# A change to a kernel

A Trainium2 kernel in raw Bass. Each change is traced through the code before it is run; then its result is given, and at the end why.

## The inputs

The reference program's inputs, by name, type and shape:

~~~text
x: float32 [32, 112, 256]
ctx_768: float32 [32, 375, 192]
L0_xattn_Wq: float32 [256, 512]
L0_xattn_Wk: float32 [192, 512]
L0_xattn_Wv: float32 [192, 512]
L0_xattn_Wout: float32 [512, 256]
L0_xattn_bout: float32 [256]
L0_ffn_Wr: float32 [256, 8]
L0_ffn_rb: float32 [8]
L0_ffn_W1: float32 [8, 256, 512]
L0_ffn_W2: float32 [8, 512, 256]
L0_ffn_W3: float32 [8, 256, 512]
L0_ffn_Ws1: float32 [256, 512]
L0_ffn_Ws2: float32 [512, 256]
L0_ffn_Ws3: float32 [256, 512]
~~~

## The kernel

This version passes the check below. Parts that the changes do not touch are left out, as marked.

~~~python
from contextlib import ExitStack
import concourse.bass as bass
from concourse import mybir
F32 = mybir.dt.float32
F32R = mybir.dt.float32r
U32 = mybir.dt.uint32
ALU = mybir.AluOpType
ACT = mybir.ActivationFunctionType
AX = mybir.AxisListType
EPS = 1e-5
def wait(eng, sem, count):
    if not isinstance(count, int) or count > 0:
        eng.wait_ge(sem, count)
UNIT_BANKS = 3
PROLOGUE = ["c0", "c1", "k0", "k1", "k2", "k3", "v0", "xt0", "xt1", "v1", "q0", "v2"]
EVEN = [(["c0"], []), (["c1"], ["q1"]), (["k0"], []), (["k1"], ["k2"]), (["v0"], []), (["k3"], ["wout"]), (["v1"], []), (["v2"], ["xt0", "xt1"])]
ODD = [(["c0"], []), (["c1"], []), (["k0"], []), (["k1"], ["k2"]), (["v0"], []), (["k3"], ["wout"]), (["q0"], []), (["v1"], ["v2"])]
# ... lines 18 to 33 left out
        before = len(PROLOGUE) - 1
# ... lines 35 to 53 left out
def build(nc, x, ctx, Wq, Wk, Wv, Wout, bout, Wr, rb, W1, W2, W3, Ws1, Ws2, Ws3, out):
    B, N, D = x.shape
    _, M, C = ctx.shape
    INNER = Wq.shape[1]
    HEADS, DH = 8, INNER // 8
    E, _, H = W1.shape
    TOKENS = B * N
    KR = 125
    KT = M // KR
    ME = M + 1
# ... lines 64 to 66 left out
    assert KT * KR == M and CT == 64 and DH == 64 and D == 256 and B % 2 == 0
    QSCALE = DH ** -0.5
# ... lines 69 to 78 left out
    x1_dram = nc.dram_tensor("x1_scratch", (TOKENS, D), F32, kind="Internal").ap()
    top = ExitStack()
    sb = lambda name, shape, dt=F32, at=top: at.enter_context(nc.sbuf_tensor(name, shape, dt))
    sem = lambda name: top.enter_context(nc.semaphore(name))
    with top:
# ... lines 84 to 97 left out
        weights_in = [None, sem("weights_in1"), sem("weights_in2")]
        bout_in = sem("bout_in")
        x1_stored = [sem("x1_stored0"), sem("x1_stored1")]
        router_in = sem("router_in")
        sw_hi, sw_lo = sem("sw_hi"), sem("sw_lo")
        def load_expert(eng, w1, w3, w2, s):
            eng.dma_start(stage[:, 0:1024].rearrange("p (k n) -> p k n", k=2),
                          w1.rearrange("(k p) n -> p k n", p=128)).then_inc(s, 16)
            eng.dma_start(stage[:, 1024:2048].rearrange("p (k n) -> p k n", k=2),
                          w3.rearrange("(k p) n -> p k n", p=128)).then_inc(s, 16)
            eng.dma_start(stage[:, 2048:3072].rearrange("p (k n) -> p k n", k=4),
# ... lines 109 to 111 left out
def attention(nc, g):
    (x, ctx, Wq, Wk, Wv, Wout, bout, Ws1, Ws2, Ws3) = (g[k] for k in "x ctx Wq Wk Wv Wout bout Ws1 Ws2 Ws3".split())
    (N, D, M, ME, INNER, HEADS, DH, KR, KT, CT, PAIRS, N2, QSCALE) = (
        g[k] for k in "N D M ME INNER HEADS DH KR KT CT PAIRS N2 QSCALE".split())
# ... lines 116 to 123 left out
    sem = lambda name: own.enter_context(nc.semaphore(name))
    with own:
        wq_hi, wq_lo = sb("wq_hi", [128, 2, INNER], F32R), sb("wq_lo", [128, 2, INNER], F32R)
        wk_hi, wk_lo = sb("wk_hi", [128, 2, INNER], F32R), sb("wk_lo", [128, 2, INNER], F32R)
        wv_hi, wv_lo = sb("wv_hi", [128, 2, INNER], F32R), sb("wv_lo", [128, 2, INNER], F32R)
        wo_hi, wo_lo = sb("wo_hi", [128, 4, D], F32R), sb("wo_lo", [128, 4, D], F32R)
        bout_sb = sb("bout_sb", [N, D])
        x_in = sb("x_in", [N, 2, D])
        xn = sb("xn", [N, 2, D])
        stats = sb("stats", [N, 2, 6])
        mean_var = sb("mean_var", [N, 2, 2])
        var_eps = sb("var_eps", [N, 2])
        minus_half, eps = sb("minus_half", [N, 2]), sb("eps", [N, 2])
        rstd = sb("rstd", [N, 2])
        xT_hi, xT_lo = sb("xT_hi", [128, 2, N2], F32R), sb("xT_lo", [128, 2, N2], F32R)
        ctx_in = [sb(f"ctx_in{i}", [KR, KT, 256]) for i in range(2)]
        cT_hi, cT_lo = sb("cT_hi", [128, ME], F32R), sb("cT_lo", [128, ME], F32R)
        cT_tail = sb("cT_tail", [128, ME], F32R)
        q_hi, q_lo = sb("q_hi", [128, HEADS, 2, N], F32R), sb("q_lo", [128, HEADS, 2, N], F32R)
        k_hi = [sb(f"k_hi{i}", [128, 4, ME], F32R) for i in range(2)]
        k_lo = [sb(f"k_lo{i}", [128, 4, ME], F32R) for i in range(2)]
        v_hi = [sb(f"v_hi{i}", [KR, KT, INNER], F32R) for i in range(2)]
        v_lo = [sb(f"v_lo{i}", [KR, KT, INNER], F32R) for i in range(2)]
        probs = sb("probs", [N, 4, M])
        neg_max, row_sum, inv_sum = sb("neg_max", [N, 16]), sb("row_sum", [N, 16]), sb("inv_sum", [N, 16])
        pT_hi = sb("pT_hi", [KR, 2, KT, 2, N], F32R)
        pT_lo = sb("pT_lo", [KR, 2, KT, 2, N], F32R)
        oT_hi = [sb(f"oT_hi{i}", [128, 4, N], F32R) for i in range(2)]
        oT_lo = [sb(f"oT_lo{i}", [128, 4, N], F32R) for i in range(2)]
        x_res = [sb(f"x_res{i}", [N, D]) for i in range(2)]
        S_BANK, PT_BANK, O_BANK, U_BANK = bank[0:2], bank[2:4], bank[4], bank[5:8]
# ... lines 155 to 164 stand in the diff
        res_biased = sem("res_biased")
        scores_made, max_ready, exp_ready, inv_ready, probs_ready = (
            sem(n) for n in "scores_made max_ready exp_ready inv_ready probs_ready".split())
        first_loaded, first_stats, first_var, first_var_eps, first_rstd, first_normed = (
            sem("first_" + n) for n in "loaded stats var var_eps rstd normed".split())
        norm_consts2, wr_hi_ready, wr_ready = sem("norm_consts2"), sem("wr_hi_ready"), sem("wr_ready")
        pT_made, pT_hi_ready, pT_ready = sem("pT_made"), sem("pT_hi_ready"), sem("pT_ready")
        o_made, o_hi_ready, o_ready = sem("o_made"), sem("o_hi_ready"), sem("o_ready")
        AW = [("k", 0), ("k", 1), ("v", 0), ("v", 1), ("q", 0), ("q", 1), ("o", 0), ("o", 1)]
        AW_LOADS = {"k": 48, "v": 48, "q": 32, "o": 16}
        HI = {"q": wq_hi, "k": wk_hi, "v": wv_hi, "o": wo_hi}
        LO = {"q": wq_lo, "k": wk_lo, "v": wv_lo, "o": wo_lo}
        def piece(t, kind, i):
            return t[:, 2 * i:2 * i + 2, :] if kind == "o" else t[:, i, :]
# ... lines 179 to 184 stand in the diff
        def ps_q(ps, rows):
            return ps[rows, 0:2 * N2].rearrange("p (m b n) -> p m b n", m=2, b=2)
        def rounds(eng, body):
            body(0, False)
            with eng.Fori(1, PAIRS - 1) as p:
                body(p, False)
            body(PAIRS - 1, True)
        def ctx_rows(b):
            return ctx[bass.ds(b, 1), :, :].rearrange("o (t r) c -> r (o t) c", r=KR)
        def batch_of(b):
            return x[bass.ds(b, 1), :, :].rearrange("o r d -> (o r) d")
        def x_rows(b, n):
            return x[bass.ds(b, n), :, :].rearrange("b r d -> r b d")
        block = own.enter_context(nc.Block())
        @block.sync
        def _(sp):
            def load_ctx(b, i):
                rows = ctx_rows(b)
                sp.dma_start(ctx_in[i][:, :, 0:192], rows).then_inc(ctx_loaded[i], 16)
                sp.dma_start(ctx_in[i][:, :, 192:256], rows[:, :, 128:192]).then_inc(ctx_loaded[i], 16)
            def load_weight(w, n, kind, split_rows):
                sp.dma_start(stage[:, n * 512:(n + 1) * 512], w[0:128, :]).then_inc(aw_in[kind], 16)
                if split_rows:
                    sp.dma_start(stage[0:64, (n + 1) * 512:(n + 2) * 512], w[128:192, :]).then_inc(aw_in[kind], 16)
                    sp.dma_start(stage[64:128, (n + 1) * 512:(n + 2) * 512], w[128:192, :]).then_inc(aw_in[kind], 16)
                else:
                    sp.dma_start(stage[:, (n + 1) * 512:(n + 2) * 512], w[128:256, :]).then_inc(aw_in[kind], 16)
            load_ctx(0, 0)
            sp.dma_start(x_in[:], x_rows(0, 2)).then_inc(x_loaded, 16)
            load_weight(Wk, 0, "k", True)
            load_weight(Wv, 2, "v", True)
            load_weight(Wq, 4, "q", False)
            sp.dma_start(stage[:, 3072:4096].rearrange("p (k n) -> p k n", k=4),
                         Wout.rearrange("(k p) n -> p k n", p=128)).then_inc(aw_in["o"], 16)
            sp.dma_start(bout_sb[:], bout.rearrange("(o d) -> o d", o=1).to_broadcast([N, D])).then_inc(bout_in, 16)
            load_ctx(1, 1)
            sp.dma_start(wr[:], Wr.rearrange("(k p) e -> p k e", p=128)).then_inc(router_in, 16)
            sp.dma_start(rb_sb[:], rb.rearrange("(o e) -> o e", o=1).to_broadcast([128, E])).then_inc(router_in, 16)
            sp.dma_start(x_res[0][:], x[0]).then_inc(res_loaded[0], 16)
            sp.dma_start(x_res[1][:], x[1]).then_inc(res_loaded[1], 16)
            sp.wait_ge(xn_ready, 1)
            sp.dma_start(x_in[:], x_rows(2, 2)).then_inc(x_loaded, 16)
# ... lines 227 to 233 stand in the diff
                sp.dma_start(x1_dram[bass.ds(b * N, N), :], x1[i][:]).then_inc(x1_stored[i], 16)
            def body(p, last):
                first = isinstance(p, int) and p == 0
                two_more = not isinstance(p, int) or p + 2 < PAIRS
                if not last:
                    sp.wait_ge(unit_made, unit_count(p, False, last, "c1"))
                    load_ctx(2 * p + 3, 1)
                if not first:
                    store(2 * p - 1, 1, unit_count(p, False, last, "wout"))
                    sp.dma_start(x_res[1][:], batch_of(2 * p + 1)).then_inc(res_loaded[1], 16)
                if two_more:
                    sp.wait_ge(xn_ready, p + 2)
                    sp.dma_start(x_in[:], x_rows(2 * p + 4, 2)).then_inc(x_loaded, 16)
                    sp.wait_ge(unit_made, unit_count(p, True, last, "c1"))
                    load_ctx(2 * p + 4, 0)
                store(2 * p, 0, unit_count(p, True, last, "wout"))
                if not last:
                    sp.dma_start(x_res[0][:], batch_of(2 * p + 2)).then_inc(res_loaded[0], 16)
            body(0, False)
            with sp.Fori(1, PAIRS - 2) as p:
                body(p, False)
            body(PAIRS - 2, False)
            for i in range(2):
                sp.wait_ge(x1_stored[i], 16 * (PAIRS - 2))
            sp.dma_start(x1_first[:], x1_dram[0:CHUNK, :].rearrange("(t p) d -> p t d", p=128)).then_inc(first_loaded, 16)
            body(PAIRS - 1, True)
            sp.wait_ge(unit_done, unit_count(PAIRS - 1, True, True, "wout") + 1)
            sp.dma_start(x1_dram[(2 * PAIRS - 1) * N:2 * PAIRS * N, :], x1[1][:]).then_inc(x1_stored[1], 16)
            sp.wait_ge(sw_hi, PIECES)
            sp.wait_ge(sw_lo, PIECES)
            load_expert(sp, W1[0], W3[0], W2[0], weights_in[2])
        @block.gpsimd
        def _(pool):
            pool.memset(ident[:], 0.0).then_inc(ident_zero, 1)
            pool.memset(minus_half[:], -0.5).then_inc(norm_consts, 1)
            pool.memset(eps[:], EPS).then_inc(norm_consts, 1)
            pool.memset(minus_half2[:], -0.5).then_inc(norm_consts2, 1)
            pool.memset(eps2[:], EPS).then_inc(norm_consts2, 1)
            pool.wait_ge(ident_zero, 1)
            pool.affine_select(out=ident[:], in_=ident[:], compare_op=ALU.not_equal, fill=1.0, base=0,
                               pattern=[[-1, 128]], channel_multiplier=1).then_inc(ident_ready, 1)
            def rstd_of(n):
                pool.wait_ge(var_ready, n)
                pool.tensor_tensor(var_eps[:], mean_var[:, :, 1], eps[:], ALU.add).then_inc(var_eps_ready, 1)
                pool.wait_ge(var_eps_ready, n)
                pool.tensor_tensor(rstd[:], var_eps[:], minus_half[:], ALU.pow).then_inc(rstd_ready, 1)
            def add_bout(i, n):
                pool.wait_ge(res_loaded[i], 16 * n)
# ... lines 282 to 287 stand in the diff
            def body(p, last):
                for s in range(16):
                    pool.wait_ge(inv_ready, 16 * p + s + 1)
                    pool.tensor_tensor(probs[:, s % 4, :], probs[:, s % 4, :],
                                       inv_sum[:, s:s + 1].to_broadcast([N, M]), ALU.mult).then_inc(probs_ready, 1)
                    if s == 2 and not last:
                        rstd_of(p + 2)
                    if s == 5 and last:
                        pool.wait_ge(norm_consts2, 2)
                        pool.wait_ge(first_var, 1)
                        pool.tensor_tensor(var_eps2[:], mean_var2[:, :, 1], eps2[:], ALU.add).then_inc(first_var_eps, 1)
                        pool.wait_ge(first_var_eps, 1)
                        pool.tensor_tensor(rstd2[:], var_eps2[:], minus_half2[:], ALU.pow).then_inc(first_rstd, 1)
                    if s in (1, 9) and not (isinstance(p, int) and p == 0):
                        add_bout(s // 8, p + 1)
                if isinstance(p, int) and p == 0:
                    pool.wait_ge(weights_in[1], 48)
                    for j in range(PIECES):
                        cols = slice(j * 512, (j + 1) * 512)
                        pool.wait_ge(sw_hi, j + 1)
                        pool.tensor_tensor(w_lo1[:, cols], stage[:, cols], w_hi1[:, cols].bitcast(F32),
                                           ALU.subtract).then_inc(sw_lo, 1)
# ... lines 310 to 316 stand in the diff
            def unit(n_made, name, b, ps):
                act.wait_ge(unit_made, n_made)
                if name[0] == "x":
                    j = int(name[2])
                    act.activation(xT_hi[:, :, j * N:(j + 1) * N],
                                   ps[:, 0:2 * N].rearrange("p (k n) -> p k n", k=2), ACT.Copy).then_inc(unit_hi, 1)
                elif name[0] == "t":
                    act.activation(firstT_hi[:, int(name[1]), :], ps[:], ACT.Copy).then_inc(unit_hi, 1)
                elif name == "c0":
                    act.activation(cT_hi[:, 0:M], ps[:, 0:M], ACT.Copy).then_inc(unit_hi, 1)
                elif name == "c1":
                    act.activation(cT_tail[:, 0:M], ps[:, 0:M], ACT.Copy).then_inc(unit_hi, 1)
                elif name[0] == "q":
                    for half in range(2):
                        rows, heads = slice(64 * half, 64 * half + 64), heads_of(name, half)
                        last = act.activation(q_hi[rows, heads, :, :], ps_q(ps, rows), ACT.Copy)
                    last.then_inc(unit_hi, 1)
                elif name[0] == "k":
                    act.activation(k_hi[b][:, int(name[1]), :], ps[:, 0:ME], ACT.Copy).then_inc(unit_hi, 1)
# ... lines 336 to 341 stand in the diff
                bk = O_BANK
                act.activation(oT_hi[j // 4][0:64, j % 4, :], bk[0:64, 0:N], ACT.Copy)
                act.activation(oT_hi[j // 4][64:128, j % 4, :], bk[64:128, N:N2], ACT.Copy).then_inc(o_hi_ready, 1)
            def slot(p, last, s, lead):
                gh = 16 * p + s
                odd = s // 8
                first = isinstance(p, int) and p == 0
                if lead:
                    act.wait_ge(max_ready, gh + 1)
                    wait(act, pT_made, gh - 3)
                    act.activation(probs[:, s % 4, :], S_BANK[s % 2][0:N, 0:M], ACT.Exp, bias=neg_max[:, s:s + 1],
                                   accum_out=row_sum[:, s:s + 1]).then_inc(exp_ready, 1)
                early, late = slots_of(p, bool(odd), last)[s % 8] if lead else ([], [])
                def run(names):
                    for name in names:
                        if name != "wout":
                            unit(unit_count(p, bool(odd), last, name), name, 1 - odd,
                                 U_BANK[bank_of(p, bool(odd), last, name)])
                run(early)
                if not (first and s < 2) and s < 18:
                    t = s - 2
                    act.wait_ge(pT_made, gh - 1)
                    wait(act, o_made, 8 * p + t // 2 - 1)
                    act.activation(pT_hi[:, (t // 2) % 2, :, t % 2, :],
                                   PT_BANK[t % 2][0:KR, 0:KT * N].rearrange("p (t n) -> p t n", t=KT),
                                   ACT.Copy).then_inc(pT_hi_ready, 1)
                run(late)
                if s % 2 == 0 and not (first and s < 4):
                    o_part(8 * p + s // 2 - 2, (s // 2 - 2) % 8)
            def body(p, last):
                for s in range(16):
                    slot(p, last, s, True)
                if isinstance(p, int) and p == 0:
                    act.wait_ge(weights_in[1], 48)
                    for j in range(PIECES):
                        cols = slice(j * 512, (j + 1) * 512)
                        act.activation(w_hi1[:, cols], stage[:, cols], ACT.Copy).then_inc(sw_hi, 1)
                    act.wait_ge(router_in, 32)
                    act.activation(wr_hi[:], wr[:], ACT.Copy).then_inc(wr_hi_ready, 1)
            rounds(act, body)
            for s in range(16, 19):
                slot(PAIRS - 1, True, s, False)
        @block.vector
        def _(dve):
            def statistics(n):
                dve.wait_ge(x_loaded, 16 * n)
                dve.bn_stats(stats[:, 0, :], x_in[:, 0, :])
                dve.bn_stats(stats[:, 1, :], x_in[:, 1, :]).then_inc(stats_done, 1)
                dve.wait_ge(x_loaded, 16)
                dve.wait_ge(stats_done, n)
                dve.bn_aggr(mean_var[:, 0, :], stats[:, 0, :])
                dve.bn_aggr(mean_var[:, 1, :], stats[:, 1, :]).then_inc(var_ready, 1)
            def normed(n):
                dve.wait_ge(rstd_ready, n)
                dve.wait_ge(var_ready, n)
                for j in range(2):
                    last = dve.tensor_scalar(xn[:, j, :], x_in[:, j, :], mean_var[:, j, 0:1], rstd[:, j:j + 1],
                                             ALU.subtract, ALU.mult)
                last.then_inc(xn_ready, 1)
            def first_statistics():
                dve.wait_ge(first_loaded, 16)
                for t in range(TC):
                    last = dve.bn_stats(stats2[:, t, :], x1_first[:, t, :])
                last.then_inc(first_stats, 1)
                dve.wait_ge(first_stats, 1)
# ... lines 407 to 428 stand in the diff
                    cols = slice(int(name[2]) * N, (int(name[2]) + 1) * N)
                    dve.tensor_tensor(xT_lo[:, :, cols], ps[:, 0:2 * N].rearrange("p (k n) -> p k n", k=2),
                                      xT_hi[:, :, cols].bitcast(F32), ALU.subtract).then_inc(unit_done, 1)
                elif name[0] == "t":
                    dve.tensor_tensor(firstT_lo[:, int(name[1]), :], ps[:], firstT_hi[:, int(name[1]), :].bitcast(F32),
                                      ALU.subtract).then_inc(unit_done, 1)
                elif name == "c0":
                    dve.tensor_tensor(cT_lo[:, 0:M], ps[:, 0:M], cT_hi[:, 0:M].bitcast(F32), ALU.subtract).then_inc(unit_done, 1)
                elif name == "c1":
                    dve.tensor_tensor(cT_tail[64:128, 0:M], ps[64:128, 0:M], cT_tail[64:128, 0:M].bitcast(F32),
                                      ALU.subtract).then_inc(unit_done, 1)
                elif name[0] == "q":
                    for half in range(2):
                        rows, heads = slice(64 * half, 64 * half + 64), heads_of(name, half)
                        last = dve.tensor_tensor(q_lo[rows, heads, :, :], ps_q(ps, rows),
                                                 q_hi[rows, heads, :, :].bitcast(F32), ALU.subtract)
                    last.then_inc(unit_done, 1)
                elif name[0] == "k":
                    m = int(name[1])
                    dve.tensor_tensor(k_lo[b][:, m, :], ps[:, 0:ME], k_hi[b][:, m, :].bitcast(F32),
                                      ALU.subtract).then_inc(unit_done, 1)
                elif name[0] == "v":
                    t = int(name[1])
                    dve.tensor_tensor(v_lo[b][:, t, :], ps[0:KR, :], v_hi[b][:, t, :].bitcast(F32),
                                      ALU.subtract).then_inc(unit_done, 1)
            def residual(count, i, n_res, n_store, ps):
                dve.wait_ge(unit_made, count)
# ... lines 456 to 462 stand in the diff
                if name == "wout":
                    residual(unit_count(p, odd, last, name), 0 if odd else 1,
                             2 * p + 1 if odd else 2 * p, p if odd else p - 1, ps)
                else:
                    unit(split_count(p, odd, last, name), name, 0 if odd else 1, ps)
            def slot(p, last, s, lead):
                gh = 16 * p + s
                odd = bool(s // 8)
                first = isinstance(p, int) and p == 0
                if lead:
                    dve.wait_ge(scores_made, gh + 1)
                    dve.tensor_reduce(neg_max[:, s:s + 1], S_BANK[s % 2][0:N, 0:M], AX.X, ALU.max,
                                      negate=True).then_inc(max_ready, 1)
                if s == 0 and not first:
                    for name in ODD[7][1]:
                        run(p - 1, True, False, name)
                elif 0 < s <= 16 and not (last and s == 16):
                    was_odd = (s - 1) // 8 == 1
                    for name in slots_of(p, was_odd, last)[(s - 1) % 8][1]:
                        run(p, was_odd, last, name)
                if lead:
                    dve.wait_ge(exp_ready, gh + 1)
                    dve.reciprocal(inv_sum[:, s:s + 1], row_sum[:, s:s + 1]).then_inc(inv_ready, 1)
                if s % 2 == 1 and not (first and s < 5):
                    j = ((s - 1) // 2 - 2) % 8
                    dve.wait_ge(o_hi_ready, 8 * p + (s - 1) // 2 - 1)
                    dve.tensor_tensor(oT_lo[j // 4][0:64, j % 4, :], O_BANK[0:64, 0:N],
                                      oT_hi[j // 4][0:64, j % 4, :].bitcast(F32), ALU.subtract)
                    dve.tensor_tensor(oT_lo[j // 4][64:128, j % 4, :], O_BANK[64:128, N:N2],
                                      oT_hi[j // 4][64:128, j % 4, :].bitcast(F32), ALU.subtract).then_inc(o_ready, 1)
                for name in slots_of(p, odd, last)[s % 8][0] if lead else []:
                    run(p, odd, last, name)
                if not (first and s < 2) and s < 18:
                    t = s - 2
                    dve.wait_ge(pT_hi_ready, gh - 1)
                    dve.tensor_tensor(pT_lo[:, (t // 2) % 2, :, t % 2, :],
                                      PT_BANK[t % 2][0:KR, 0:KT * N].rearrange("p (t n) -> p t n", t=KT),
                                      pT_hi[:, (t // 2) % 2, :, t % 2, :].bitcast(F32),
                                      ALU.subtract).then_inc(pT_ready, 1)
                if s == 1 and lead and not last:
                    statistics(p + 2)
                if s == 4 and lead and not last:
                    normed(p + 2)
                if s == 3 and last:
                    first_statistics()
                if s == 7 and last:
                    dve.wait_ge(first_rstd, 1)
                    for t in range(TC):
                        mm = dve.tensor_scalar(xn2[:, t, :], x1_first[:, t, :], mean_var2[:, t, 0:1],
                                               rstd2[:, t:t + 1], ALU.subtract, ALU.mult)
                    mm.then_inc(first_normed, 1)
                if s == 12 and last:
                    dve.wait_ge(wr_hi_ready, 1)
                    dve.tensor_tensor(wr_lo[:], wr[:], wr_hi[:].bitcast(F32), ALU.subtract).then_inc(wr_ready, 1)
# ... lines 517 to 525 left out
        def _(pe):
            def product(o, pairs):
                for n, (lhsT, rhs) in enumerate(pairs):
                    mm = pe.matmul(o, lhsT, rhs, start=(n == 0), stop=(n == len(pairs) - 1))
                return mm
            def unit(count, name, b, ps):
# ... lines 532 to 539 left out
                        mm = pe.transpose(ps[:, t * 128:(t + 1) * 128], xn2[:, t, k * 128:(k + 1) * 128], ident[:])
                elif name[0] == "c":
                    c = int(name[1]) * 128
                    for t in range(KT):
                        mm = pe.transpose(ps[:, t * KR:(t + 1) * KR], ctx_in[b][:, t, c:c + 128], ident[0:KR, 0:KR])
                elif name[0] == "q":
                    for m in range(2):
                        cols = slice((2 * int(name[1]) + m) * 128, (2 * int(name[1]) + m + 1) * 128)
                        mm = product(ps[:, m * N2:(m + 1) * N2],
                                     [(w[:, k, cols], v[:, k, :]) for k in range(2)
                                      for w, v in ((wq_hi, xT_hi), (wq_hi, xT_lo), (wq_lo, xT_hi))])
                elif name[0] == "k":
                    cols = slice(int(name[1]) * 128, int(name[1]) * 128 + 128)
                    mm = product(ps[:, 0:ME], [(wk_hi[:, 0, cols], cT_hi[:]), (wk_hi[:, 0, cols], cT_lo[:]),
                                              (wk_lo[:, 0, cols], cT_hi[:]), (wk_hi[:, 1, cols], cT_tail[:]),
                                              (wk_lo[:, 1, cols], cT_tail[:])])
                elif name[0] == "v":
                    r = slice(int(name[1]) * KR, (int(name[1]) + 1) * KR)
                    mm = product(ps[0:KR, :], [(cT_hi[:, r], wv_hi[:, 0, :]), (cT_lo[:, r], wv_hi[:, 0, :]),
                                               (cT_hi[:, r], wv_lo[:, 0, :]), (cT_tail[:, r], wv_hi[:, 1, :]),
                                               (cT_tail[:, r], wv_lo[:, 1, :])])
                elif name == "wout":
                    mm = product(ps[0:N, 0:D], [(o[b][:, k, :], w[:, k, :]) for k in range(4)
                                                for o, w in ((oT_hi, wo_hi), (oT_lo, wo_hi), (oT_hi, wo_lo))])
                mm.then_inc(unit_made, 1)
            pe.wait_ge(ident_ready, 1)
            for n, name in enumerate(PROLOGUE):
                if name == "xt0":
                    pe.wait_ge(xn_ready, 1)
# ... lines 569 to 583 stand in the diff
                first = isinstance(p, int) and p == 0
                h = s % 8
                if lead:
                    if s in (0, 4):
                        pe.wait_ge(unit_done, kv_count(p, False, last, f"q{s // 4}"))
                    pe.wait_ge(unit_done, kv_count(p, odd, last, f"k{h // 2}"))
                    wait(pe, exp_ready, gh - 1)
                    i, m = int(odd), h // 2
                    product(S_BANK[s % 2][0:N, 0:ME], [(q_hi[:, h, i, :], k_hi[i][:, m, :]),
                                                      (q_hi[:, h, i, :], k_lo[i][:, m, :]),
                                                      (q_lo[:, h, i, :], k_hi[i][:, m, :])]).then_inc(scores_made, 1)
                early, late = slots_of(p, odd, last)[h] if lead else ([], [])
                def run(name):
                    count = unit_count(p, odd, last, name)
                    if name == "xt0":
                        pe.wait_ge(xn_ready, p + 2)
                    if name == "c0":
                        pe.wait_ge(ctx_loaded[0 if odd else 1], 32 * (p + 2 if odd else p + 1))
                    if name == "k0":
                        pe.wait_ge(unit_done, unit_count(p, odd, last, "c1"))
                    if name == "q0":
                        pe.wait_ge(unit_done, unit_count(p, False, last, "xt1"))
# ... lines 606 to 612 stand in the diff
                for name in early:
                    run(name)
                if not (first and s < 2) and s < 18:
                    t = s - 2
                    pe.wait_ge(probs_ready, gh - 1)
                    wait(pe, pT_ready, gh - 3)
                    for kt in range(KT):
                        mm = pe.transpose(PT_BANK[t % 2][0:KR, kt * N:(kt + 1) * N],
                                          probs[:, t % 4, kt * KR:(kt + 1) * KR], ident[0:N, 0:N])
                    mm.then_inc(pT_made, 1)
                for name in late:
                    run(name)
                if s % 2 == 0 and not (first and s < 4):
                    a = 8 * p + s // 2 - 2
                    j = (s // 2 - 2) % 8
                    i, m = j // 4, j % 4
                    pe.wait_ge(pT_ready, 2 * a + 2)
                    if m == 0:
                        pe.wait_ge(unit_done, kv_count(p, i == 1, last, "v2"))
                    wait(pe, o_ready, a)
                    vh, vl, cols = v_hi[i], v_lo[i], slice(m * 128, (m + 1) * 128)
                    pt = [t[:, j % 2, :, :, :].rearrange("p t e n -> p t (e n)") for t in (pT_hi, pT_lo)]
                    product(O_BANK[:, 0:N2],
                            [(v[:, kt, cols], w[:, kt, :]) for kt in range(KT)
                             for v, w in ((vh, pt[0]), (vh, pt[1]), (vl, pt[0]))]).then_inc(o_made, 1)
            def body(p, last):
                for s in range(16):
                    slot(p, last, s, True)
# ... lines 641 to 647 left out
def experts(nc, g):
# ... lines 649 to 659 left out
    sem = lambda name: own.enter_context(nc.semaphore(name))
    with own:
# ... lines 662 to 683 left out
        x1_loaded = [sem(f"x1_loaded{c}") for c in range(CHUNKS)]
        consts = sem("consts2")
        stats_done, var_ready, var_eps_ready, rstd_ready, xn_ready = (
            sem(n + "2") for n in "stats_done var_ready var_eps_ready rstd_ready xn_ready".split())
        xT_made, xT_hi_ready, xT_ready = sem("xT_made"), sem("xT_hi_ready"), sem("xT_ready")
        logits_made, logits_ready = sem("logits_made"), sem("logits_ready")
        route = sem("route")
        chosen_ready, chosen_exp = sem("chosen_ready"), sem("chosen_exp")
        a3_made, a1_made = sem("a3_made"), sem("a1_made")
        tanh_ready, gate_ready, hidden_ready = sem("tanh_ready"), sem("gate_ready"), sem("hidden_ready")
        h_hi_ready, h_ready = sem("h_hi_ready"), sem("h_ready")
        y_made, y_added = sem("y_made"), sem("y_added")
        piece_hi, piece_lo = sem("piece_hi"), sem("piece_lo")
        out_stored = sem("out_stored")
# ... lines 698 to 701 left out
        def routed(eng, step, between=None):
            def pair(i, last):
                for odd in range(2):
# ... lines 705 to 707 left out
                    with eng.Fori(0, 3) as j:
                        for k in range(2):
                            step(n + 2 * j + 1 + k, 2 * j + 1 + k, odd, e, 1 + k, True, last)
            with eng.Fori(0, LAST_PAIR) as i:
                pair(i, False)
            pair(LAST_PAIR, True)
        def tokens(c):
            if isinstance(c, int) and c == 0:
                return firstT_hi, firstT_lo, slice(0, CHUNK)
# ... lines 717 to 739 left out
        def _(pool):
# ... lines 741 to 743 left out
            def rstd_of(c):
                pool.wait_ge(var_ready, c)
                pool.tensor_scalar(var_eps[:], mean_var[:, :, 1], EPS, 1.0, ALU.add, ALU.mult).then_inc(var_eps_ready, 1)
                pool.wait_ge(var_eps_ready, c)
                pool.tensor_tensor(rstd[:], var_eps[:], minus_half[:], ALU.pow).then_inc(rstd_ready, 1)
            def lo_of_hidden(n, s):
                for m in range(MH):
                    pool.wait_ge(h_hi_ready, MH * n + m + 1)
                    pool.tensor_tensor(hT_lo[s][:, m, :], hidden[:, m % 2, :], hT_hi[s][:, m, :].bitcast(F32),
                                       ALU.subtract).then_inc(h_ready, 1)
            def lo_of_piece(n, j, buf):
                pool.wait_ge(piece_hi, PIECES * n + j + 1)
                cols = bass.ds(j * 512, 512)
                pool.tensor_tensor(w_lo[buf][:, cols], stage[:, cols], w_hi[buf][:, cols].bitcast(F32),
                                   ALU.subtract).then_inc(piece_lo, 1)
# ... lines 759 to 771 left out
        def _(act):
            def hi_of_x(c):
                hi, _, cols = tokens(c)
                for k in range(2):
                    act.wait_ge(xT_made, 2 * c + k - 1)
                    act.activation(hi[:, k, cols], X_BANK[k][:], ACT.Copy).then_inc(xT_hi_ready, 1)
# ... lines 778 to 807 left out
        def _(dve):
            def statistics(c):
                dve.wait_ge(x1_loaded[c], 16)
                for t in range(TC):
                    last = dve.bn_stats(stats[:, t, :], acc[:, c * TC + t, :])
                last.then_inc(stats_done, 1)
                dve.wait_ge(stats_done, c)
                for t in range(TC):
                    last = dve.bn_aggr(mean_var[:, t, :], stats[:, t, :])
                last.then_inc(var_ready, 1)
            def normed(c):
                dve.wait_ge(rstd_ready, c)
                wait(dve, xT_made, 2 * (c - 1))
                for t in range(TC):
                    last = dve.tensor_scalar(xn[:, t, :], acc[:, c * TC + t, :], mean_var[:, t, 0:1],
                                             rstd[:, t:t + 1], ALU.subtract, ALU.mult)
                last.then_inc(xn_ready, 1)
            def lo_of_x(c, k):
                hi, lo, cols = tokens(c)
                dve.wait_ge(xT_hi_ready, 2 * c + k - 1)
                dve.tensor_tensor(lo[:, k, cols], X_BANK[k][:], hi[:, k, cols].bitcast(F32),
                                  ALU.subtract).then_inc(xT_ready, 1)
            def link(count):
                dve.wait_ge(route, count)
            def take_logits(c):
                t = slice(c * TC, (c + 1) * TC)
                dve.wait_ge(logits_made, c + 1)
                dve.tensor_scalar(logits[:, t, :], X_BANK[0][:, 0:TC * E].rearrange("p (t e) -> p t e", e=E),
                                  RSCALE, None, ALU.mult).then_inc(logits_ready, 1)
# ... lines 837 to 849 left out
            def units(n, ms=range(MH)):
                for m in ms:
# ... lines 852 to 854 left out
                    dve.scalar_tensor_tensor(gate[:], tanh[:, m % 2, :], 1.0, H_BANK[0][m % 2][:],
                                             ALU.add, ALU.mult).then_inc(gate_ready, 1)
# ... lines 857 to 859 left out
                    dve.scalar_tensor_tensor(hidden[:, m % 2, :], gate[:], 0.5, H_BANK[1][m % 2][:],
                                             ALU.mult, ALU.mult).then_inc(hidden_ready, 1)
            def add_y(n, c, e, ts=range(TC)):
                for t in ts:
# ... lines 864 to 866 left out
                    dve.scalar_tensor_tensor(dst, Y_BANK[t % 2][:, 0:D],
                                             share[:, bass.ds(e, 1), at].rearrange("p a b -> p (a b)"), dst,
                                             ALU.mult, ALU.add).then_inc(y_added, 1)
# ... lines 870 to 879 left out
            def their_logits():
                n = 3 * CHUNKS + 2
                link(n)
                for i in range(2):
                    last = dve.tensor_tensor(picked[:, i], pick[:, i], logits[:], ALU.mult)
# ... lines 885 to 892 left out
                for i in range(2):
                    last = dve.tensor_tensor(chosen[:, i, :], chosen[:, i, :], most[:], ALU.subtract)
                last.then_inc(chosen_ready, 1)
            def softmax_sum():
# ... lines 897 to 902 left out
                for i in range(2):
                    last = dve.tensor_tensor(chosen[:, i, :], chosen[:, i, :], total_inv[:], ALU.mult)
                last.then_inc(route, 1)
            def shares():
                n = 3 * CHUNKS + 8
                link(n)
                for i in range(2):
                    last = dve.tensor_tensor(picked[:, i], pick[:, i],
                                             chosen[:, i, :].rearrange("p (t o) -> p t o", o=1).to_broadcast([128, TILES, E]),
                                             ALU.mult)
# ... lines 913 to 917 left out
            statistics(1)
            for c in range(CHUNKS):
# ... lines 920 to 925 left out
                if more:
                    normed(c + 1)
# ... lines 928 to 946 left out
                if c + 2 < CHUNKS:
                    statistics(c + 2)
# ... lines 949 to 957 left out
        def _(pe):
            def product(o, pairs):
                for n, (lhsT, rhs) in enumerate(pairs):
# ... lines 961 to 970 left out
            def router(c):
                hi, lo, cols = tokens(c)
                for t in range(TC):
                    tok = slice(t * 128, (t + 1) * 128)
                    mm = product(X_BANK[0][:, t * E:(t + 1) * E],
                                 [(v[:, k, cols][:, tok], w[:, k, :]) for k in range(2)
                                  for v, w in ((hi, wr_hi), (lo, wr_hi), (hi, wr_lo))])
                mm.then_inc(logits_made, 1)
            def up(n, c, buf):
                hi, lo, tok = tokens(c)
                for m in range(MH):
                    wait(pe, hidden_ready, MH * n + m - 1)
                    for o, base, made in ((H_BANK[0], 1024, a3_made), (H_BANK[1], 0, a1_made)):
                        cols = [slice(base + k * 512 + m * 128, base + k * 512 + m * 128 + 128) for k in range(2)]
                        product(o[m % 2][:], [(w[:, cols[k]], v[:, k, tok]) for k in range(2)
                                              for w, v in ((w_hi[buf], hi), (w_hi[buf], lo), (w_lo[buf], hi))]
# ... lines 987 to 989 left out
            def down(n, buf, s):
                pe.wait_ge(h_ready, MH * (n + 1))
                for t in range(TC):
                    wait(pe, y_added, TC * n + t - 1)
                    tok = slice(t * 128, (t + 1) * 128)
                    w2 = [slice(2048 + k * D, 2048 + (k + 1) * D) for k in range(MH)]
# ... lines 996 to 1014 left out
def kernel(**inputs):
# ... lines 1016 to 1021 left out
    for name in _INS:
        a = _np.ascontiguousarray(inputs[name])
        arrays[f"in_{name}"] = a
        args.append(nc.dram_tensor(f"in_{name}", a.shape, _mybir.dt.from_np(a.dtype), kind="ExternalInput").ap())
    out = nc.dram_tensor("out_0", inputs["x"].shape, _mybir.dt.float32, kind="ExternalOutput").ap()
# ... lines 1027 to 1029 left out
~~~

## The check

Each version is built for the chip and then run in the instruction-level simulator with its race detector on. The run must end, and the outputs must be finite and agree with the reference within bounds. A version can fail by a data race, a semaphore race, a deadlock, NaN or inf, wrong values, a read of memory that it has not written, or a refusal by the build. The simulator fills memory that was never written with NaN and refuses most reads of bytes that still belong to an earlier tile.

## Change 1, to the kernel above

~~~diff
--- before.py
+++ after.py
@@ -155,10 +155,12 @@
         x_loaded = sem("x_loaded")
         ctx_loaded = [sem("ctx_loaded0"), sem("ctx_loaded1")]
         res_loaded = [sem("res_loaded0"), sem("res_loaded1")]
-        norm_consts, zeros_ready, ident_zero = sem("norm_consts"), sem("zeros_ready"), sem("ident_zero")
+        norm_consts, ident_zero = sem("norm_consts"), sem("ident_zero")
+        zeros_ready, q_zeros = sem("zeros_ready"), sem("q_zeros")
         ident_ready = sem("ident_ready")
         aw_in = {kind: sem(f"aw_in_{kind}") for kind in "kvqo"}
-        aw_hi, aw_lo = sem("aw_hi"), sem("aw_lo")
+        aw_hi = sem("aw_hi")
+        aw_lo = {kind: sem(f"aw_lo_{kind}") for kind in "kvqo"}
         stats_done, var_ready, var_eps_ready, rstd_ready, xn_ready = (
             sem(n) for n in "stats_done var_ready var_eps_ready rstd_ready xn_ready".split())
         unit_made, unit_hi, unit_done = sem("unit_made"), sem("unit_hi"), sem("unit_done")
@@ -179,6 +181,15 @@
         def staged(n, kind):
             s = stage[:, n * 512:(n + 1) * 512]
             return s.rearrange("p (k n) -> p k n", k=2) if kind == "o" else s
+        def split_lo(eng, n):
+            kind, i = AW[n]
+            eng.wait_ge(aw_hi, n + 1)
+            rows = slice(0, 64) if kind in "kv" and i == 1 else slice(0, 128)
+            lo, hi, w = piece(LO[kind], kind, i)[rows], piece(HI[kind], kind, i)[rows].bitcast(F32), staged(n, kind)[rows]
+            if kind == "q":
+                eng.scalar_tensor_tensor(lo, w, QSCALE, hi, ALU.mult, ALU.subtract).then_inc(aw_lo[kind], 1)
+            else:
+                eng.tensor_tensor(lo, w, hi, ALU.subtract).then_inc(aw_lo[kind], 1)
         def heads_of(name, half):
             first = 4 * int(name[1]) + half
             return slice(first, first + 3, 2)
@@ -227,7 +238,8 @@
             sp.wait_ge(unit_made, PROLOGUE.index("c1") + 1)
             load_ctx(2, 0)
             sp.wait_ge(aw_hi, len(AW))
-            sp.wait_ge(aw_lo, len(AW))
+            for kind in "kvqo":
+                sp.wait_ge(aw_lo[kind], 2)
             load_expert(sp, Ws1, Ws3, Ws2, weights_in[1])
             def store(b, i, count):
                 sp.wait_ge(unit_done, count)
@@ -282,6 +294,10 @@
                 pool.tensor_tensor(x_res[i][:], x_res[i][:], bout_sb[:], ALU.add).then_inc(res_biased, 1)
             pool.wait_ge(norm_consts, 2)
             rstd_of(1)
+            for n in (2, 3):
+                split_lo(pool, n)
+            for n in (6, 7):
+                split_lo(pool, n)
             pool.wait_ge(bout_in, 16)
             add_bout(0, 1)
             add_bout(1, 1)
@@ -310,7 +326,8 @@
             rounds(pool, body)
         @block.scalar
         def _(act):
-            for n, (kind, i) in enumerate(AW):
+            def split_hi(n):
+                kind, i = AW[n]
                 act.wait_ge(aw_in[kind], AW_LOADS[kind])
                 act.activation(piece(HI[kind], kind, i), staged(n, kind), ACT.Copy,
                                scale=QSCALE if kind == "q" else 1.0).then_inc(aw_hi, 1)
@@ -336,6 +353,8 @@
                 elif name[0] == "v":
                     act.activation(v_hi[b][:, int(name[1]), :], ps[0:KR, :], ACT.Copy).then_inc(unit_hi, 1)
             for n, name in enumerate(PROLOGUE):
+                for i in {"k0": range(6), "k1": (6, 7)}.get(name, ()):
+                    split_hi(i)
                 unit(n + 1, name, 0, U_BANK[n % UNIT_BANKS])
             def o_part(a, j):
                 act.wait_ge(o_made, a + 1)
@@ -407,22 +426,6 @@
                 for t in range(TC):
                     last = dve.bn_aggr(mean_var2[:, t, :], stats2[:, t, :])
                 last.then_inc(first_var, 1)
-            statistics(1)
-            normed(1)
-            for t in (q_hi, q_lo):
-                for half in range(2):
-                    dve.memset(t[64 * half:64 * half + 64, :, :, :].rearrange(
-                        "p (m e) b n -> p m e (b n)", e=2)[:, :, 1 - half, :].bitcast(F32), 0.0).then_inc(zeros_ready, 1)
-            dve.memset(wk_lo[64:128, 1, :].bitcast(F32), 0.0).then_inc(zeros_ready, 1)
-            dve.memset(wv_lo[64:128, 1, :].bitcast(F32), 0.0).then_inc(zeros_ready, 1)
-            for t in (cT_hi, cT_lo, cT_tail):
-                dve.memset(t[:, M:ME].bitcast(F32), 0.0).then_inc(zeros_ready, 1)
-            for n, (kind, i) in enumerate(AW):
-                dve.wait_ge(aw_hi, n + 1)
-                rows = slice(0, 64) if kind in "kv" and i == 1 else slice(0, 128)
-                dve.scalar_tensor_tensor(piece(LO[kind], kind, i)[rows], staged(n, kind)[rows],
-                                         QSCALE if kind == "q" else 1.0, piece(HI[kind], kind, i)[rows].bitcast(F32),
-                                         ALU.mult, ALU.subtract).then_inc(aw_lo, 1)
             def unit(n_hi, name, b, ps):
                 dve.wait_ge(unit_hi, n_hi)
                 if name[0] == "x":
@@ -456,7 +459,23 @@
                 dve.wait_ge(res_biased, n_res)
                 wait(dve, x1_stored[i], 16 * n_store)
                 dve.tensor_tensor(x1[i][:], ps[0:N, 0:D], x_res[i][:], ALU.add).then_inc(unit_done, 1)
+            def zero_heads(t):
+                for half in range(2):
+                    dve.memset(t[64 * half:64 * half + 64, :, :, :].rearrange(
+                        "p (m e) b n -> p m e (b n)", e=2)[:, :, 1 - half, :].bitcast(F32), 0.0).then_inc(q_zeros, 1)
+            for t in (wk_lo, wv_lo):
+                dve.memset(t[64:128, 1, :].bitcast(F32), 0.0).then_inc(zeros_ready, 1)
+            for t in (cT_hi, cT_lo, cT_tail):
+                dve.memset(t[:, M:ME].bitcast(F32), 0.0).then_inc(zeros_ready, 1)
+            zero_heads(q_hi)
+            statistics(1)
             for n, name in enumerate(PROLOGUE):
+                if name == "k0":
+                    normed(1)
+                    for i in (0, 1, 4, 5):
+                        split_lo(dve, i)
+                if name == "k1":
+                    zero_heads(q_lo)
                 unit(n + 1, name, 0, U_BANK[n % UNIT_BANKS])
             def run(p, odd, last, name):
                 ps = U_BANK[bank_of(p, odd, last, name)]
@@ -569,15 +588,16 @@
                 if name == "c0":
                     pe.wait_ge(ctx_loaded[0], 32)
                 if name == "k0":
-                    pe.wait_ge(zeros_ready, 9)
-                    pe.wait_ge(aw_lo, 2)
+                    pe.wait_ge(zeros_ready, 5)
+                    pe.wait_ge(aw_lo["k"], 2)
                     pe.wait_ge(unit_done, n)
                 if name == "v0":
-                    pe.wait_ge(aw_lo, 4)
+                    pe.wait_ge(aw_lo["v"], 2)
                 if name == "q0":
-                    pe.wait_ge(aw_lo, 6)
+                    pe.wait_ge(aw_lo["q"], 2)
                     pe.wait_ge(unit_done, PROLOGUE.index("xt1") + 1)
                 unit(n + 1, name, 0, U_BANK[n % UNIT_BANKS])
+            pe.wait_ge(q_zeros, 4)
             def slot(p, last, s, lead):
                 gh = 16 * p + s
                 odd = bool(s // 8)
@@ -606,7 +626,7 @@
                     if name == "t0":
                         pe.wait_ge(first_normed, 1)
                     if name == "wout" and first:
-                        pe.wait_ge(aw_lo, 8)
+                        pe.wait_ge(aw_lo["o"], 2)
                     if name == "wout":
                         pe.wait_ge(o_ready, 8 * p + 4 if odd else 8 * p)
                     unit(count, name, 0 if odd else 1, U_BANK[bank_of(p, odd, last, name)])
~~~

### Trace

1. The diff, hunk by hunk.
   - Semaphores: `q_zeros` is new, and `aw_lo` becomes a dict of four (k, v, q, o).
   - `split_lo(eng, n)`: reads `stage` and the HI weights, writes the LO weights, increments `aw_lo[kind]`.
   - SP: waits for 2 on each `aw_lo` before the Ws loads overwrite `stage`.
   - Pool: splits 2, 3, 6, 7 after `rstd_of(1)`.
   - ACT: `split_hi` is a function, called for 0..5 before unit k0 and for 6, 7 before k1.
   - DVE: the old preamble is removed. It is replaced by memsets on `zeros_ready`, `zero_heads(q_hi)` and `statistics(1)`, with `normed(1)`, splits 0, 1, 4, 5 and `zero_heads(q_lo)` inside the prologue.
   - PE: `zeros_ready` 5, per-kind `aw_lo` waits, and `q_zeros` 4 after the prologue.

2. Which pieces are split, and by whom? `AW` indices are 0,1=k, 2,3=v, 4,5=q, 6,7=o. DVE takes 0, 1, 4, 5 and Pool takes 2, 3, 6, 7, so all eight occur once. Each `aw_lo[kind]` reaches 2 from a single engine. No count can be met by a mixture of engines. `aw_hi` is raised only by ACT, in order 0..7, because `range(6)` comes before `(6, 7)`. The wait `aw_hi >= n + 1` therefore names exactly piece n.

3. Can the start deadlock? ACT does unit c0 (`unit_made` 1), then c1 (2). Next come `split_hi` 0..5, which need only `aw_in` k 48, v 48 and q 32. SP issues those loads, and the one for "o", before its first wait, `sp.wait_ge(xn_ready, 1)`.
   DVE does its memsets and `statistics(1)`, which needs `x_loaded` 16. It then does c0 and c1 on `unit_hi` 1 and 2, and then `normed(1)` on `rstd_ready` 1.
   Pool gives that in `rstd_of(1)`, before any split, from `var_ready` 1 and `norm_consts` 2. DVE then waits for `aw_hi` 1, 2, 5, 6, all raised before ACT blocks at unit k0. So `aw_lo["k"]` reaches 2, PE issues k0 and `unit_made` is 3.

4. Pool's split 6 waits for `aw_hi` 7, which ACT raises only after unit k0. Does k0 need Pool's split 6 or 7? It needs `zeros_ready` 5, `aw_lo["k"]` 2 and `unit_done` 2, and none of them depends on it. PE v0 is prologue index 6 and needs `aw_lo["v"]` 2. Pool gives that after `aw_hi` 3 and 4, already raised. PE xt0 needs `xn_ready` 1, given by DVE before its k0 unit. PE q0 needs `aw_lo["q"]` 2, which DVE gives before its own k0 unit, and `unit_done` for xt1, index 8, so 9. DVE reaches it in prologue order. No cycle closes.

5. The later side of SP: it waits for `unit_made` 2, `aw_hi` 8 and four `aw_lo` values of 2. `aw_hi` 8 comes before ACT's unit k1, and Pool's 7 follows. Nothing in the prologue needs a DMA behind that wait, since `load_ctx(1, 1)` and the `x_res` loads are earlier. Overwriting `stage` 0..3071 is safe: all HI readers (8) and all LO readers (2 × 4) are counted.

6. Zero counts. `zeros_ready` gets one for `wk_lo`, one for `wv_lo` and three for the cT tails, which makes 5, the number awaited. The old 9 was 4 + 2 + 3, and the four moved to `q_zeros`. `zero_heads` runs twice with two halves each, so 4. The wait `pe.wait_ge(q_zeros, 4)` stands before the first `slot`. The second call is at "k1", within the prologue, so it is always reached.

7. Does anything read q before the zeros? The zeroed parts of `q_hi` and `q_lo` are read only by score products in `slot`, after that wait. Can a memset overwrite real q data? For half 0 the memset takes rows 0:64 at e = 1, the odd heads. `heads_of("q0", 0)` is `slice(0, 3, 2)`, heads 0 and 2, on those rows. For half 1 it takes even heads on rows 64:128, while the data goes to heads 1 and 3. The bytes are disjoint for ACT and DVE alike. The DVE memsets also stand ahead of the DVE q0 unit, and q0's matmul waits on `unit_done` 9, raised after them on that strict-FIFO engine. That does not have to carry completion, because the bytes do not overlap.

8. `wv_lo` is now written by two engines. Pool's split 3 has `rows = slice(0, 64)` for i = 1, and DVE's memset covers 64:128 of i = 1. Split 2 covers all rows of i = 0. These are disjoint. PE v0 reads both after `zeros_ready` 5 (waited for at k0, earlier in PE's stream) and `aw_lo["v"]` 2. The same holds for `wk_lo`, both parts on DVE with both counts awaited.

9. HI weights read by PE. The `aw_hi` ordering is transitive: each `aw_lo[kind]` increment follows a wait for that piece's `aw_hi`. For wout, `aw_lo["o"]` 2 implies `aw_hi` 7 and 8. Later wouts follow the first on PE.

10. cT tails: the memsets touch column M only, ACT writes 0:M, and k0 reads all ME after `zeros_ready` 5 and `unit_done` 2. v0 reads columns below M. `xn` and `rstd`: `normed(1)` waits for `rstd_ready` and `var_ready`. Refilling `x_in` waits for `xn_ready` 1, raised by the last reader; the statistics reads fed `var_ready`, which was waited for first. Moving `normed` later only delays that refill.

11. Are the operands legal on Pool? It gets only `tensor_tensor` with SUBTRACT over SBUF, fp32 in and F32R out, the form of the existing `w_lo1` line. The Trainium skill (GPSIMD Engine Reference) bars Pool from PSUM, and `stage`, HI and LO are all SBUF. `scalar_tensor_tensor` is used only for q, which DVE handles. Kind "o" has three [128, 2, 256] operands; k and v have [rows, 512]. All start at partition 0. That page also warns that consecutive Pool instructions do not order different cores. The splits read nothing an earlier Pool instruction wrote, and their consumers wait on semaphores.

12. Values: for k, v and o the old multiplication by 1.0 then subtraction equals a plain subtraction. q keeps QSCALE on both the hi and lo sides. Lo minus hi has the right sign: `w - hi`.

13. PSUM rotation: the prologue still uses `U_BANK[n % 3]`. Unit order on PE, ACT and DVE is unchanged, so the reuse waits see the same counts. The bank-wait lines inside PE `unit` are left out, but the diff does not alter them. The work inserted before a unit only delays its `unit_done`.

14. Names and space: `split_lo` uses `AW`, `piece`, `staged`, HI, LO and `aw_lo`, all bound before the block bodies run. In ACT's prologue `split_hi` has its own `kind, i`, so `n` of the loop survives. Four more semaphores are few against the 256 on the core, of which some are reserved. No buffer grows.

15. Weighing: no fault was found. The riskiest new access is Pool's split of v and o, read by PE and followed by SP's overwrite of `stage`. It closes with `pe.wait_ge(aw_lo["v"], 2)`, `pe.wait_ge(aw_lo["o"], 2)` and `sp.wait_ge(aw_lo[kind], 2)`. The remaining doubt is the left-out lines. The forecast is a pass.

Verdict before the run: it passes the check (chance of passing: 90 in 100).

### Result

The version passed the check.

## Why change 1 passed

A near version failed with a data race:

~~~text
RaceCondition: Serialization hazard (Pool instruction with Q7 core 4 writing SBUF partitions 64-79 then Pool instruction with Q7 core 0 writing SBUF partitions 64-79): the earlier instruction is Pool instruction #9 and engine Pool is only synchronized with Pool instructions through #4 when the current instruction issues; two Q7 cores both reading, or both writing, the same 16 SBUF partitions at the same time can corrupt data and hang the Pool engine (seen on trn2 hardware). Make the Pool engine wait for the earlier instruction's completion before it issues the current one.
Earlier instruction:
[cut]
~~~

From that version to this one:

~~~diff
--- before.py
+++ after.py
@@ -282,8 +282,4 @@
             pool.memset(minus_half2[:], -0.5).then_inc(norm_consts2, 1)
             pool.memset(eps2[:], EPS).then_inc(norm_consts2, 1)
-            for t in (wk_lo, wv_lo):
-                pool.memset(t[64:128, 1, :].bitcast(F32), 0.0).then_inc(zeros_ready, 1)
-            for t in (cT_hi, cT_lo, cT_tail):
-                pool.memset(t[:, M:ME].bitcast(F32), 0.0).then_inc(zeros_ready, 1)
             pool.wait_ge(ident_zero, 1)
             pool.affine_select(out=ident[:], in_=ident[:], compare_op=ALU.not_equal, fill=1.0, base=0,
@@ -301,8 +297,4 @@
             for n in (2, 3):
                 split_lo(pool, n)
-            for t in (q_hi, q_lo):
-                for half in range(2):
-                    pool.memset(t[64 * half:64 * half + 64, :, :, :].rearrange(
-                        "p (m e) b n -> p m e (b n)", e=2)[:, :, 1 - half, :].bitcast(F32), 0.0).then_inc(q_zeros, 1)
             for n in (6, 7):
                 split_lo(pool, n)
@@ -468,4 +460,13 @@
                 wait(dve, x1_stored[i], 16 * n_store)
                 dve.tensor_tensor(x1[i][:], ps[0:N, 0:D], x_res[i][:], ALU.add).then_inc(unit_done, 1)
+            def zero_heads(t):
+                for half in range(2):
+                    dve.memset(t[64 * half:64 * half + 64, :, :, :].rearrange(
+                        "p (m e) b n -> p m e (b n)", e=2)[:, :, 1 - half, :].bitcast(F32), 0.0).then_inc(q_zeros, 1)
+            for t in (wk_lo, wv_lo):
+                dve.memset(t[64:128, 1, :].bitcast(F32), 0.0).then_inc(zeros_ready, 1)
+            for t in (cT_hi, cT_lo, cT_tail):
+                dve.memset(t[:, M:ME].bitcast(F32), 0.0).then_inc(zeros_ready, 1)
+            zero_heads(q_hi)
             statistics(1)
             for n, name in enumerate(PROLOGUE):
@@ -474,4 +475,6 @@
                     for i in (0, 1, 4, 5):
                         split_lo(dve, i)
+                if name == "k1":
+                    zero_heads(q_lo)
                 unit(n + 1, name, 0, U_BANK[n % UNIT_BANKS])
             def run(p, odd, last, name):
~~~

The easiest place to break was the zeroing of half tensors. `t[64:128, 1, :]` and the second half of `zero_heads` start at partition 64. In a Pool instruction the Q7 cores are counted from the operand's start partition, so core 0 writes partitions 64-79 there. In an instruction starting at 0 and spanning 128 partitions, core 4 writes them. The message gives the rule: two Q7 cores both writing the same 16 partitions, with no wait for the earlier instruction's completion, is a hazard.

The near version had these memsets as `pool.memset`. It failed with core 4 first, then core 0, on partitions 64-79, with Pool synchronized only through #4 when #9 was the earlier instruction. The message does not name the pair. Likely the later one is a memset starting at 64, after an instruction starting at 0.

Here the memsets are `dve.memset(t[64:128, 1, :]...)` and `dve.memset(t[64 * half:64 * half + 64, ...])`. Every Pool compute instruction printed for this version starts at partition 0: the memsets, `affine_select`, the splits with `slice(0, 64)` or `slice(0, 128)`, and the later tensor operations. Each core therefore keeps its own partitions.

The counts also hold: `zeros_ready` 5, `q_zeros` 4, and 2 on each `aw_lo`.

The trace in hindsight. The forecast was right. Step 11 holds the deciding fact, "All start at partition 0", but it used it for operand legality only; its point on stale reads rests on what the splits read. It did not raise two cores writing the same partitions, nor note that the half-tensor memsets starting at 64 are safe because they are on `dve`. Steps 2 to 8 recount correctly.

Step 12 is false in "Lo minus hi has the right sign": the code computes lo as `w` minus `hi`.

Step 13 rested on left-out bank-wait lines in PE `unit`. The pass settles that doubt for the simulator only. A chip run is not run.

To carry over. When Pool gains compute instructions or zeroing is moved between engines, compare the start partitions of neighbouring Pool operands. If they differ and both instructions write the same 16 partitions through different Q7 cores, a wait for the earlier instruction's completion or an explicit drain is needed.
